# A change to a kernel

A Trainium2 kernel in raw Bass for eight cores. Each change is traced through the code before it is run; then its result is given, and at the end why.

## The inputs

The reference program's inputs, by name, type and shape, before any split over the cores:

~~~text
L0_attn_x: float32 [16, 2048, 1024]
L0_attn_conv_w: float32 [1024, 7]
L0_attn_norm1_w: float32 [1024]
L0_attn_norm2_w: float32 [1024]
L0_attn_Wdecay: float32 [1024, 1024]
L0_attn_bdecay: float32 [1024]
L0_attn_Wgate: float32 [1024, 1024]
L0_attn_bgate: float32 [1024]
L0_attn_state_scale: float32 []
L0_attn_Wk: float32 [1024, 256]
L0_attn_M: float32 [256, 256]
L0_attn_Wmem: float32 [256, 1024]
L0_attn_mem_scale: float32 []
L0_attn_Wc: float32 [3072, 1024]
L0_attn_bc: float32 [1024]
L0_attn_Wup: float32 [1024, 4096]
L0_attn_Wg: float32 [1024, 4096]
L0_attn_Wdown: float32 [4096, 1024]
L0_ffn_gate_W: float32 [1024, 8]
L0_ffn_W1: float32 [8, 1024, 512]
L0_ffn_b1: float32 [8, 512]
L0_ffn_W2: float32 [8, 512, 1024]
L0_ffn_b2: float32 [8, 1024]
L0_ffn_Ws1: float32 [1024, 512]
L0_ffn_bs1: float32 [512]
L0_ffn_Ws2: float32 [512, 1024]
L0_ffn_bs2: float32 [1024]
L0_ffn_route_scale: float32 []
~~~

## The kernel

This version passes the check below. Parts that the changes do not touch are left out, as marked.

~~~python
import numpy as np
from collections import Counter
from contextlib import ExitStack
import concourse.bass as bass
import concourse.mybir as mybir
from concourse.bass_utils import run_bass_kernel_spmd
F32 = mybir.dt.float32
BF16 = mybir.dt.bfloat16
I32 = mybir.dt.int32
AF = mybir.ActivationFunctionType
ALU = mybir.AluOpType
AX = mybir.AxisListType
P = 128
T = 2048
NSEQ = 2
D = 1024
# ... lines 17 to 19 left out
NTILE = T // P
# ... lines 21 to 23 left out
E = 8
H = 512
HP = 8
NT = NSEQ * NTILE
NB = NSEQ * NF
# ... lines 29 to 31 left out
KB = 1024
TJ = NTILE * 2 + 7
NJ = NSEQ * TJ
TJ4 = (TJ + 3) // 4 * 4
# ... lines 36 to 48 left out
    def wait_ge(self, sem, value):
        if value > self.seen.get(sem.name, 0):
            self.eng.wait_ge(sem, value)
            self.seen[sem.name] = value
# ... lines 53 to 57 left out
    def step(self, inst):
        self.n += 1
        inst.then_inc(self.sem, 1)
    def sync(self):
        if self.n:
            self.w.wait_ge(self.sem, self.n)
class Region:
    def __init__(self, nc, base):
        self.nc = nc
        self.at = base
    def take(self, name, shape, dt=F32):
        size = 2 if dt == BF16 else 4
        n = size * int(np.prod(shape[1:]))
        t = self.nc.alloc_sbuf_tensor_at(name, list(shape), dt, offset=self.at)
        self.at += (n + 31) // 32 * 32
        assert self.at <= 229344, (name, self.at)
        return t
def build():
    nc = bass.Bass("TRN2", target_bir_lowering=False)
    def din(name, shape, dt=F32):
        return nc.dram_tensor(name, list(shape), dt, kind="ExternalInput").ap()
    x_in = din("x", [NSEQ, T, D])
    y_out = nc.dram_tensor("y", [NSEQ, T, D], F32, kind="ExternalOutput").ap()
# ... lines 81 to 93 left out
    def scratch(name, shape, dt):
        return nc.dram_tensor(name, shape, dt, kind="Internal").ap()
    scr_w = scratch("scr_w", [NCH, P, 4096], BF16)
    scr_h2T = scratch("scr_h2T", [NB, P, DC, FT], BF16)
    scr_mix = scratch("scr_mix", [NSEQ, T, D], F32)
    scr_x1 = scratch("scr_x1", [NSEQ, T, D], F32)
# ... lines 100 to 106 stand in the diff
    tri_i = const("tri_i", np.triu(np.ones((P, P)), 1))
    pcol_i = const("pcol_i", np.arange(P).reshape(P, 1))
# ... lines 109 to 115 stand in the diff
        def sem(name):
            return es.enter_context(nc.semaphore(name))
        keep = Region(nc, SB0)
        eye_f = keep.take("eye_f", [P, P])
        at_eye = keep.at
        eye_b = keep.take("eye_b", [P, P], BF16)
        ones_b = keep.take("ones_b", [1, P], BF16)
        consts = keep.take("consts", [P, 8])
        n1w = keep.take("n1w", [P, DC]); n2w = keep.take("n2w", [P, DC])
        bd_c = keep.take("bdcol", [P, DC]); bg_c = keep.take("bgcol", [P, DC])
        cw_c = keep.take("cwcol", [P, DC * 7])
# ... lines 127 to 132 stand in the diff
        mvz = keep.take("mvz", [P, TPF, 2]); rz = keep.take("rz", [P, TPF])
        mvx = keep.take("mvx", [P, TPF, 2]); rx = keep.take("rx", [P, TPF])
        ve = keep.take("ve", [P, 2, TPF]); neghalf = keep.take("neghalf", [P, TPF])
        at_gt = keep.at
# ... lines 137 to 148 stand in the diff
        G2 = [keep.take(f"G2_{s}", [P, NTILE, 1]) for s in range(NSEQ)]
        SL1 = [keep.take(f"SL1_{s}", [P, NTILE], I32) for s in range(NSEQ)]
        SL2 = [keep.take(f"SL2_{s}", [P, NTILE], I32) for s in range(NSEQ)]
        TE = [keep.take(f"TE{s}", [P, TJ4], I32) for s in range(NSEQ)]
        GF = [keep.take(f"GF{s}", [P, NTILE, E + 1], BF16) for s in range(NSEQ)]
        mvo = keep.take("mvo", [P, 2, 2]); ro = keep.take("ro", [P, 2, 1]); nmo = keep.take("nmo", [P, 2, 1])
        top = keep.at
        ab = Region(nc, top)
        WdV = ab.take("WdV", [P, DC, D], BF16); WgV = ab.take("WgV", [P, DC, D], BF16)
        at_wk = ab.at
        WkV = ab.take("WkV", [P, DC, DM], BF16)
        diags = ab.take("diags", [P, DC * 7 * P], BF16)
        at_wc = ab.at
        Wc1V = ab.take("Wc1V", [P, DC, D], BF16); Wc2V = ab.take("Wc2V", [P, DC, D], BF16)
        at_y = ab.at
        YV = ab.take("YV", [P, 2, D], BF16)
        bcb = ab.take("bcb", [P, D])
        at_tmp = ab.at
# ... lines 167 to 185 left out
        ring = [rg.take(f"ring{i}", [P, 4096], BF16) for i in range(RING)]
# ... lines 187 to 207 left out
        rt = Region(nc, at_g)
        hsT = [rt.take(f"hsT{i}", [P, 4, FT], BF16) for i in range(4)]
        rt = Region(nc, at_s)
        xgT = [rt.take(f"xgT{i}", [P, DC, P], BF16) for i in range(2)]
        yev = [rt.take(f"yev{i}", [P, D]) for i in range(2)]
        Ws2V = rt.take("Ws2V", [P, 4, D], BF16)
        assert rt.at <= at_b
        rt = Region(nc, at_c)
        yb1 = [rt.take(f"yb1_{i}", [P, D]) for i in range(3)]
        yb2 = [rt.take(f"yb2_{i}", [P, D]) for i in range(2)]
        at_hg = rt.at
        hg = rt.take("hg", [P, H], BF16)
        hgT = rt.take("hgT", [P, 4, P], BF16)
        x1b = rt.take("x1b", [P, D])
        assert rt.at <= at_p
        yb1L = [Region(nc, page_at[3 + i]).take(f"yb1L_{i}", [P, D]) for i in range(5)]
        yb2L = [Region(nc, page_at[3 + i] + 4 * KB).take(f"yb2L_{i}", [P, D]) for i in range(5)]
        Ws1L = Region(nc, page_at[2]).take("Ws1L", [P, DC, H], BF16)
        xsL = [Region(nc, page_at[i]).take(f"xsL{i}", [P, DC, FT], BF16) for i in range(2)]
        x1L = [Region(nc, at_c + 4 * KB * i).take(f"x1L_{i}", [P, D]) for i in range(5)]
        xsP = Region(nc, page_at[4]).take("xsP", [P, DC, FT], BF16)
        rt = Region(nc, at_c)
        sc = rt.take("sc", [P, NTILE, E]); oh1 = rt.take("oh1", [P, NTILE, E]); oh2 = rt.take("oh2", [P, NTILE, E])
        t1 = rt.take("t1", [P, NTILE, E]); t2 = rt.take("t2", [P, NTILE, E])
        m1 = rt.take("m1", [P, NTILE, 1]); m2 = rt.take("m2", [P, NTILE, 1]); mx = rt.take("mx", [P, NTILE, 1])
        picks = rt.take("picks", [P, E, NTILE], BF16)
        rk = rt.take("rk", [P, 2, E * NTILE]); cum = rt.take("cum", [P, E, NTILE]); base = rt.take("base", [P, E, NTILE])
        over = rt.take("over", [P, E, NTILE]); nt = rt.take("nt", [P, E, 1]); incl = rt.take("incl", [P, E, 1])
        past = rt.take("past", [P, TJ4, E]); tj = rt.take("tj", [P, TJ4])
        assert rt.at <= at_c + 8 * KB
        rt = Region(nc, at_c)
        onp = rt.take("onp", [P, 2 * NTILE, P], BF16)
# ... lines 240 to 247 stand in the diff
            return pp[b // 2][:, (b % 2) * FT:(b % 2 + 1) * FT]
        def bankb(b, half_):
            return bank(b).bitcast(BF16)[:, half_ * FT:(half_ + 1) * FT]
        pairs = (pp[2], pp[3])
        def half(ap, hh):
            return ap[:, hh * FT:(hh + 1) * FT]
        def rows(dram, G):
            return dram[G // NTILE, (G % NTILE) * P:(G % NTILE + 1) * P, :]
# ... lines 256 to 266 left out
        x_land = [sem(f"x_land{i}") for i in range(8)]
# ... lines 268 to 289 left out
        xnT_acc = sem("xnT_acc"); xnT_ready = sem("xnT_ready"); xnT_ready_dve = sem("xnT_ready_dve"); xnT_out = sem("xnT_out")
        logit_acc = sem("logit_acc"); lg_ready = sem("lg_ready"); score_ready = sem("score_ready")
        picks_ready = sem("picks_ready"); gf_ready = sem("gf_ready")
        rank_acc = sem("rank_acc"); rank_copied = sem("rank_copied"); slots_ready = sem("slots_ready")
        ones_ready = sem("ones_ready"); tok_acc = sem("tok_acc"); tok_ready = sem("tok_ready")
        cast_e = sem("cast_e")
        w1_in = sem("w1_in"); w2_in = sem("w2_in")
        ws1_in = sem("ws1_in"); ws2_in = sem("ws2_in"); xs_in = [sem(f"xs_in{i}") for i in range(NF)]
# ... lines 298 to 300 left out
        t1_acc = sem("t1_acc"); xgT_ready = sem("xgT_ready"); h_acc = sem("h_acc"); gelu_ready = sem("gelu_ready")
        t2_acc = sem("t2_acc"); hgT_ready = sem("hgT_ready"); y_acc = sem("y_acc"); y_copied = sem("y_copied")
        y_st = [sem(f"y_st{i}") for i in range(2)]
        yb_in = [sem(f"yb_in{i}") for i in range(3)]; ybL_in = [sem(f"ybL_in{i}") for i in range(5)]
        sum1_ready = sem("sum1_ready"); sum2_ready = sem("sum2_ready"); varo_ready = sem("varo_ready")
        ro_ready = sem("ro_ready"); normed_ready = sem("normed_ready")
        x1b_in = sem("x1b_in")
        out_ready = sem("out_ready"); out_ready_pool = sem("out_ready_pool")
        y_out_done = [sem(f"y_out_done{i}") for i in range(3)]; y_out_doneL = [sem(f"y_out_doneL{i}") for i in range(5)]
# ... lines 310 to 314 left out
                w.wait_ge(down_acc, 32 * b + 4 * (r - 16) + 4)
        def x1_landed(w):
            for i in range(TPF):
                w.wait_ge(x1_out[i], 16 * NB)
# ... lines 319 to 331 stand in the diff
            if i < NTILE:
                return yb1[i % 3], yb2[i % 2], yb_in[i % 3], 32 * (i // 3 + 1)
            q = i - NTILE
            return yb1L[q % 5], yb2L[q % 5], ybL_in[q % 5], 32 * (q // 5 + 1)
        def sum_pair(i):
            return pp[3] if i < NTILE or i % 2 == 0 else pp[2]
        def sync_program(sp):
            w = Waits(sp)
            def load_x(G):
                sp.dma_start(out=xr[:, G % 8], in_=rows(x_in, G)).then_inc(x_land[G % 8], 16)
            def load_h2T(b):
# ... lines 343 to 348 left out
                if b == 1:
                    w.wait_ge(comb_acc, 2 * NT)
                sp.dma_start(out=h2Tin[b % 2][:], in_=scr_h2T[b]).then_inc(h2Tin_in[b % 2], 16)
            def load_chunk(n):
                if n < 4:
                    w.wait_ge(zz_acc, 2 * DC * NB)
                elif n < RING:
# ... lines 356 to 360 left out
                sp.dma_start(out=ring[n % RING][:], in_=scr_w[n % NCH]).then_inc(ring_in[n % RING], 16)
            for dst, src in ((eye_f[:], eye_i), (cw_c[:], cw_i)):
                sp.dma_start(out=dst, in_=src).then_inc(eye_in, 16)
            for tt in range(TPF):
                load_x(tt)
            for dst, src in ((n1w[:], n1w_i), (n2w[:], n2w_i), (bd_c[:], bd_i), (bg_c[:], bg_i), (sscol[:], ss_i),
                             (mscol[:], ms_i), (rscol[:], rs_i), (bcb[:], bc_i), (wrev[:, 0], wrev_i),
                             (mask[:], mask_i), (full[:, 0], full_i), (jrow[:, :, 0], jrow_i), (pcol[:], pcol_i), (bs1c[:], bs1_i)):
                sp.dma_start(out=dst, in_=src).then_inc(consts_in, 16)
            for tt in range(TPF):
                load_x(TPF + tt)
            for F in range(NB):
# ... lines 373 to 376 left out
                for G in range(F * TPF, (F + 1) * TPF):
                    w.wait_ge(mixed_ready, 2 * (G + 1))
                    sp.dma_start(out=rows(scr_mix, G), in_=xr[:, G % 8]).then_inc(mix_out[G % 8], 16)
# ... lines 380 to 385 left out
                sp.dma_start(out=scr_h2T[F], in_=h2Tst[:]).then_inc(h2T_out, 16)
            def load_page(i):
                w.wait_ge(cast_e, 16 * 18)
                sp.dma_start(out=page[i][:], in_=scr_e[i]).then_inc(w1_in if i < 8 else w2_in, 16)
            def load_xs(b, dst):
                w.wait_ge(xnT_out, 16 * (b + 1))
                sp.dma_start(out=dst, in_=scr_xnT[b]).then_inc(xs_in[b % NF], 16)
            def store_xnT(b):
# ... lines 394 to 396 left out
                sp.dma_start(out=scr_xnT[b], in_=xnT[:]).then_inc(xnT_out, 16)
            for b in range(NB):
                if b > 0:
                    load_h2T(b)
                for n in range(max(b * NCH, RING), (b + 1) * NCH):
# ... lines 402 to 407 left out
                    if b == NB - 1:
                        if r == 4:
                            w.wait_ge(tok_ready, 1)
                            sp.dma_start(out=Ws1V[:], in_=scr_e[16].rearrange("p (c n) -> p c n", c=DC)).then_inc(ws1_in, 16)
                        elif r in (6, 8):
                            load_xs((r - 6) // 2, xs[(r - 6) // 2][:])
                        elif r == 14:
                            w.wait_ge(gu_acc, 2 * FC * (NB - 1))
                            load_xs(2, xsP[:])
                        elif r == 21:
# ... lines 418 to 428 left out
            x1_landed(w)
            w.wait_ge(xn_ready, NT)
            w.wait_ge(x1_ready, NT)
            for i in range(13, 16):
                load_page(i)
            store_xnT(NB - 1)
# ... lines 435 to 453 stand in the diff
                if i in (NTILE, NTILE + TPF):
# ... lines 455 to 464 stand in the diff
            w = Waits(pool)
            own = Chain(w, pool_own)
            own.step(pool.memset(neghalf[:], -0.5))
            for h in range(2):
# ... lines 469 to 537 left out
            def gather_x(n):
                s = n // TJ
                w.wait_ge(tok_ready, s + 1)
# ... lines 541 to 543 left out
                pool.indirect_dma_start(
                    out=xg[n % NXG][:], out_offset=None, in_=scr_xn[s],
                    in_offset=bass.IndirectOffsetOnAxis(ap=TOK[s][:, n % TJ:n % TJ + 1], axis=0)
                ).then_inc(xg_in[n % NXG], 16)
            def after(b, tt, step):
                G = b * TPF + tt
# ... lines 550 to 554 left out
                elif step == 2:
                    w.wait_ge(x1_ready, G + 1)
                    pool.dma_start(out=rows(scr_x1, G), in_=zb[:, tt]).then_inc(x1_out[tt], 16)
                    if tt < 2:
                        pool.dma_start(out=xb[:, tt], in_=rows(x_in, G + 2)).then_inc(xres_in[tt], 16)
# ... lines 560 to 564 left out
                elif step == 4:
                    w.wait_ge(xn_ready, G + 1)
                    pool.dma_start(out=scr_xn[G // NTILE][(G % NTILE) * P:(G % NTILE + 1) * P, :], in_=xnr[:, tt]).then_inc(xnrow_out[tt], 16)
            for b in range(NB + 1):
# ... lines 569 to 573 left out
                for tt in range(TPF):
                    G = b * TPF + tt
                    if b:
                        w.wait_ge(x1_out[tt], 16 * b)
                    else:
                        w.wait_ge(h2_ready, NT)
                        for i in range(8):
                            w.wait_ge(mix_out[i], 16 * TPF)
                    pool.dma_start(out=zb[:, tt], in_=rows(scr_mix, G)).then_inc(mix_in[tt], 16)
                    if tt < 2:
                        pool.dma_start(out=xb[:, tt], in_=rows(x_in, G)).then_inc(xres_in[tt], 16)
                if b < 6:
                    for i in range(3 * b, 3 * b + 3):
                        cast_page(i)
# ... lines 588 to 613 stand in the diff
                own.step(pool.tensor_scalar_add(ro[:, sl], mvo[:, sl, 1:2], 1e-5))
                own.sync()
                own.step(pool.tensor_tensor(ro[:, sl], ro[:, sl], neghalf[:, 0:1], ALU.pow))
# ... lines 617 to 630 stand in the diff
                w.wait_ge(normed_ready, i + 1)
                x1_in(w, q)
                pool.tensor_tensor(y1[:], y1[:], x1L[q % 5][:], ALU.add).then_inc(out_ready_pool, 1)
# ... lines 634 to 659 stand in the diff
                for ci in range(2):
                    for tt in range(TPF):
                        c = 2 * p + ci
                        i = pe.transpose(bankb(b0, ci)[:, tt * P:(tt + 1) * P], src[:, tt, c * P:(c + 1) * P],
                                         eye_b[:])
                return i
            def turn_x(F):
                w.wait_ge(hn_ready, TPF * (F + 1))
                for p in range(4):
                    b0 = (2, 3, 0, 1)[p]
                    if F >= 2:
                        w.wait_ge(h2T_ready, DC * (F - 2) + 2 * p + 2)
                    elif F == 1:
                        w.wait_ge(sig_ready, 2 * DC)
                        w.wait_ge(Y_ready, 4)
                    turn_rows(hn, b0, p).then_inc(xT_acc, 1)
# ... lines 676 to 708 left out
            for F in range(NB):
# ... lines 710 to 745 left out
                for tt in range(TPF):
                    G = F * TPF + tt
                    pt = pairs[tt % 2]
# ... lines 749 to 772 left out
            def logits(b):
# ... lines 774 to 779 left out
                for tt in range(TPF):
                    for kc in range(DC):
                        i = pe.matmul(bank(7)[:, tt * E:(tt + 1) * E], xnT[:, kc, tt * P:(tt + 1) * P],
                                      gateW_b[:, kc, :], start=(kc == 0), stop=(kc == DC - 1))
                i.then_inc(logit_acc, 1)
            def rank(s, b0):
                w.wait_ge(picks_ready, s + 1)
                w.wait_ge(route_in, 64)
                for k, tab in enumerate((tri, ones_p)):
                    i = pe.matmul(bank(b0)[:, k * P:(k + 1) * P], tab[:], picks[:].rearrange("p e t -> p (e t)"),
                                  start=True, stop=True)
                i.then_inc(rank_acc, 1)
# ... lines 792 to 799 stand in the diff
            for b in range(NB):
                w.wait_ge(h2Tin_in[b % 2], 16 * (b // 2 + 1))
                src = h2Tin[b % 2]
                if b == NF + 1:
                    w.wait_ge(rank_copied, 1)
                for fc in range(FC):
# ... lines 806 to 808 left out
                    if b == NF + 2 and fc == 1:
                        w.wait_ge(tok_ready, 1)
                    for kind in range(2):
# ... lines 812 to 814 left out
                        for kc in range(DC):
                            i = pe.matmul(bank(2 * (fc % 2) + kind), wv[:, kc, (fc % 4) * P:(fc % 4 + 1) * P],
                                          src[:, kc, :], start=(kc == 0), stop=(kc == DC - 1))
                        i.then_inc(gu_acc, 1)
                    if b == 0 and fc == 3:
                        w.wait_ge(mixed_ready, 2 * NT)
# ... lines 821 to 867 left out
            def shared_out(i):
                pt = sum_pair(i)
                b, tt, t = i // TPF, i % TPF, i % 8
                w.wait_ge(ws2_in, 16)
# ... lines 872 to 875 left out
                elif i == NTILE + 1:
                    w.wait_ge(y_copied, 2 * NJ)
# ... lines 878 to 892 left out
            def hidden(n):
# ... lines 894 to 910 left out
                i.then_inc(h_acc, 1)
# ... lines 912 to 920 left out
            def expert_out(n):
                v = expert.pop(n)
                w.wait_ge(hgT_ready, n + 1)
                if n >= 1:
                    w.wait_ge(y_copied, 2 * n)
# ... lines 926 to 941 left out
            for n in range(NJ):
# ... lines 943 to 959 left out
                if n == TJ - 2:
                    w.wait_ge(tok_ready, 2)
# ... lines 962 to 977 left out
        def vector_program(v):
# ... lines 979 to 993 left out
            def row_stats(G):
                tt = G % TPF
                w.wait_ge(x_land[G % 8], 16 * (G // 8 + 1))
# ... lines 997 to 1006 left out
            def block_stats(F):
# ... lines 1008 to 1012 left out
                v.scalar_tensor_tensor(NMSc[:, s], mv[:, :, 0], -1.0, S1c[:, s],
                                       ALU.mult, ALU.mult).then_inc(stats_ready, 1)
            def decay(F, c):
# ... lines 1016 to 1028 left out
                v.tensor_tensor_scan(st_f[z][:], gt[z][:], dk[z][:, 1:], carC[:, c:c + 1],
                                     ALU.add, ALU.mult).then_inc(scan_ready, 1)
# ... lines 1031 to 1036 left out
            v.tensor_scalar_mul(n2w[:], n2w[:], float(np.sqrt(D))).then_inc(dve_setup, 1)
            for F in range(NB):
# ... lines 1039 to 1051 left out
                for tt in range(TPF):
                    G = F * TPF + tt
# ... lines 1054 to 1057 left out
                for tt in range(TPF):
                    G = F * TPF + tt
                    for hh in range(2):
                        w.wait_ge(comb_acc, 2 * G + hh + 1)
                        v.scalar_tensor_tensor(half(xr[:, G % 8], hh), half(pairs[tt % 2], hh), NMRc[:, G:G + 1],
                                               half(xr[:, G % 8], hh), ALU.add, ALU.add).then_inc(mixed_ready, 1)
            def finish(b, tt, step):
                G = b * TPF + tt
# ... lines 1066 to 1086 left out
                else:
# ... lines 1088 to 1092 left out
                    v.tensor_scalar(xnr[:, tt], zb[:, tt], mvx[:, tt, 0:1], rx[:, tt:tt + 1],
                                    ALU.subtract, ALU.mult).then_inc(xn_ready, 1)
            def take_logits(b):
                w.wait_ge(logit_acc, b + 1)
# ... lines 1097 to 1099 left out
                v.tensor_copy(lg[:, k:k + TPF, :].rearrange("p t e -> p (t e)"),
                              bank(7)[:, 0:TPF * E]).then_inc(lg_ready, 1)
            def spread(a, b_):
                return bass.broadcast_tensor_aps(a, b_)
# ... lines 1104 to 1121 left out
            def route(s, step):
# ... lines 1123 to 1127 left out
                elif step == 1:
                    own.step(v.scalar_tensor_tensor(t1[:], oh1[:], -1e30, sc[:], ALU.mult, ALU.add))
                    first_best(oh2, t1, m2)
                elif step == 2:
                    v.tensor_tensor(picks[:].rearrange("p e t -> p t e"), oh1[:], oh2[:],
                                    ALU.add).then_inc(picks_ready, 1)
# ... lines 1134 to 1139 left out
                elif step == 3:
                    own.step(v.tensor_tensor(t1[:], *spread(oh1[:], G1[s][:]), ALU.mult))
                    own.step(v.tensor_tensor(t2[:], *spread(oh2[:], G2[s][:]), ALU.mult))
                    own.sync()
                    v.tensor_add(GF[s][:, :, 0:E], t1[:], t2[:]).then_inc(gf_ready, 1)
                elif step == 4:
                    w.wait_ge(rank_acc, s + 1)
                    v.tensor_copy(rk[:].rearrange("p k n -> p (k n)"),
                                  bank(0 if s == 0 else 7)[:, 0:2 * P]).then_inc(rank_copied, 1)
                    w.wait_ge(rank_copied, s + 1)
# ... lines 1150 to 1156 stand in the diff
                    own.step(v.reduce_sum(nt[:, :, 0], over[:], axis=AX.X))
                    own.step(v.tensor_add(base[:].rearrange("p e t -> p (e t)"),
                                          base[:].rearrange("p e t -> p (e t)"), rk[:, 0]))
                elif step == 5:
                    own.step(v.tensor_tensor_scan(incl[:, :, 0], ones_p[:, 0:E], nt[:, :, 0], 0.0, ALU.mult, ALU.add))
                    own.sync()
                    own.step(v.tensor_tensor(nt[:], incl[:], nt[:], ALU.subtract))
                    own.step(v.tensor_tensor(past[:, :, 0:E - 1],
                                             *spread(incl[:, 0:E - 1].rearrange("p e o -> p o e"), jrow[:]), ALU.is_le))
                    own.sync()
                    a, b_ = spread(nt[:], base[:])
                    own.step(v.scalar_tensor_tensor(base[:], a, float(P), b_, ALU.mult, ALU.add))
                    own.step(v.reduce_sum(tj[:], past[:, :, 0:E - 1], axis=AX.X))
                elif step == 6:
                    slot_of(0, SL1[s], oh1)
                    slot_of(1, SL2[s], oh2)
                    v.tensor_copy(TE[s][:], tj[:]).then_inc(slots_ready, 1)
                elif step == 7:
                    own.step(v.tensor_scalar_mul(til[:, :, 0], slf[:].rearrange("p k t o -> p (k t o)"), 1.0 / P))
                    own.sync()
                    own.step(v.tensor_tensor(ge[:], *spread(til[:], jrow[:].rearrange("p j o -> p o j")), ALU.is_ge))
                elif step == 8:
                    own.step(v.reduce_sum(til[:, :, 0], ge[:], axis=AX.X))
                    own.sync()
# ... lines 1181 to 1194 stand in the diff
                    if step < ROUTE_STEPS - 1:
                        own.step(i)
                    else:
                        i.then_inc(ones_ready, 1)
# ... lines 1199 to 1209 stand in the diff
                    w.wait_ge(silu_ready, N + 1)
                    w.wait_ge(gu_acc, 2 * N + 2)
                    v.tensor_mul(gT[:, fc, :], slu[fc % 2][:], bank(2 * (fc % 2) + 1)).then_inc(ff_ready, 1)
                    if b and 1 <= fc <= 20:
# ... lines 1214 to 1219 left out
                for dh in range(2):
                    for tt in range(TPF):
                        w.wait_ge(mix_in[tt], 16 * (b + 1))
                        w.wait_ge(down_acc, 32 * b + 16 * dh + 12 + tt + 1)
                        v.tensor_add(half(zb[:, tt], dh), half(zb[:, tt], dh), bank(4 + tt)).then_inc(z_added, 1)
# ... lines 1225 to 1232 left out
            def take_in(n):
                w.wait_ge(t1_acc, n + 1)
                if n >= 2:
                    w.wait_ge(h_acc, n - 1)
                v.tensor_copy(xgT[n % 2][:].rearrange("p c n -> p (c n)"), bank(0).bitcast(BF16)).then_inc(xgT_ready, 1)
            def summed(i, step):
                s, t, sl = i // NTILE, i % NTILE, i % 2
                y1, y2, landed, count = sum_bufs(i)
                if step == 0:
                    w.wait_ge(landed, count)
                    for hh in range(2):
                        w.wait_ge(sh2_acc, 2 * i + hh + 1)
                        v.scalar_tensor_tensor(half(y1, hh), half(y1, hh), G1[s][:, t], half(sum_pair(i), hh),
                                               ALU.mult, ALU.add).then_inc(sum1_ready, 1)
                    w.wait_ge(sum1_ready, 2 * (i + 1))
                    v.scalar_tensor_tensor(y1[:], y2[:], G2[s][:, t], y1[:], ALU.mult, ALU.add).then_inc(sum2_ready, 1)
                elif step == 2:
                    w.wait_ge(normed_ready, i + 1)
                    if i < NTILE:
                        w.wait_ge(x1b_in, 16 * (i + 1))
# ... lines 1253 to 1257 left out
                    v.tensor_add(y1[:], y1[:], x1[:]).then_inc(out_ready, 1)
                else:
                    w.wait_ge(sum2_ready, i + 1)
                    for hh in range(2):
                        own.step(v.bn_stats(bns[:, sl, hh], half(y1, hh)))
# ... lines 1263 to 1267 left out
            for n in range(NJ):
                if n + 1 < NJ:
# ... lines 1270 to 1274 left out
                if n == 0:
                    for c in range(4, DC):
                        w.wait_ge(xnT_acc, 4 * (NB - 1) + c // 2 + 1)
                        w.wait_ge(xnT_out, 16 * (NB - 1))
# ... lines 1279 to 1281 left out
                if SUM_AT <= n < SUM_AT + 2 * NTILE:
                    summed((n - SUM_AT) // 2, (n - SUM_AT) % 2)
                if SUM_AT + 3 <= n and (n - SUM_AT) % 2:
                    summed((n - SUM_AT) // 2 - 1, 2)
# ... lines 1286 to 1292 stand in the diff
            w = Waits(s)
            own = Chain(w, act_own)
            n = Counter()
            def normed(F):
                for tt in range(TPF):
                    G = F * TPF + tt
# ... lines 1299 to 1341 left out
            for F in range(NB):
                for c in range(DC):
# ... lines 1344 to 1348 left out
                    s.activation(dk[z][:, 1:], bank(2 * z), AF.Sigmoid, bias=bd_c[:, c:c + 1]).then_inc(sig_ready, 1)
                    w.wait_ge(zz_acc, 2 * N + 2)
                    s.activation(gt[z][:], bank(2 * z + 1), AF.Sigmoid, bias=bg_c[:, c:c + 1]).then_inc(sig_ready, 1)
                    w.wait_ge(conv_acc, N + 1)
                    s.copy(locT[:, c], bank(4 + z)).then_inc(loc_ready, 1)
                    if c >= 2:
                        scaled_state(F, c - 2)
                for j in range(2):
                    w.wait_ge(k_acc, 2 * F + j + 1)
                    s.copy(kT[:, j], bank(j)).then_inc(kT_ready, 1)
                scaled_state(F, 6)
                if F == 0:
                    for p in range(4):
                        w.wait_ge(XT_acc, p + 1)
                        s.copy(XT[:, 2 * p:2 * p + 2, :].rearrange("p a b -> p (a b)"),
                               bank((2, 3, 0, 1)[p])).then_inc(XT_ready, 1)
# ... lines 1365 to 1378 left out
            def take_xn(b, c):
                w.wait_ge(xnT_acc, 4 * b + c // 2 + 1)
                if b:
                    w.wait_ge(xnT_out, 16 * b)
                s.copy(xnT[:, c], bankb(4 + c // 2, c % 2)).then_inc(xnT_ready, 1)
            def scores(q):
                w.wait_ge(lg_ready, NF * (q + 1))
                if q:
                    w.wait_ge(tok_ready, 1)
                    w.wait_ge(sh1_acc, 4 * NF)
                s.activation(sc[:], lg[:], AF.Sigmoid).then_inc(score_ready, 1)
            for b in range(NB):
                for fc in range(FC):
# ... lines 1392 to 1395 left out
                    s.activation(slu[fc % 2][:], bank(2 * (fc % 2)), AF.Silu).then_inc(silu_ready, 1)
# ... lines 1397 to 1407 left out
            def take_gates(q, h):
# ... lines 1409 to 1411 left out
                s.copy(GT[:], bank(2).bitcast(BF16)[0:E + 1, :]).then_inc(gt_ready, 1)
            def take_y(n):
                if n >= 2:
                    w.wait_ge(y_st[n % 2], 16 * (n // 2))
                if n == 0:
                    xnrows_landed(w, NB)
                for hh in range(2):
                    w.wait_ge(y_acc, 2 * n + hh + 1)
                    s.copy(half(yev[n % 2], hh), half(pp[2], hh)).then_inc(y_copied, 1)
# ... lines 1421 to 1425 left out
            def applied(i):
                sl = i % 2
                w.wait_ge(ro_ready, i + 1)
                w.wait_ge(sum2_ready, i + 1)
                y1 = sum_bufs(i)[0]
                s.activation(y1[:], y1[:], AF.Identity, bias=nmo[:, sl], scale=ro[:, sl]).then_inc(normed_ready, 1)
            for b in range(NF):
                take_shared(b)
            for n in range(NJ):
# ... lines 1435 to 1438 left out
                w.wait_ge(h_acc, n + 1)
                w.wait_ge(t2_acc, n)
                s.activation(hg[:], bank(1), AF.Gelu).then_inc(gelu_ready, 1)
# ... lines 1442 to 1454 left out
            s.dma_start(out=Ws1L[:], in_=scr_e[16].rearrange("p (c n) -> p c n", c=DC)).then_inc(ws1_in, 16)
            w.wait_ge(xnT_out, 16 * NB)
# ... lines 1457 to 1470 left out
        with nc.Block() as block:
            @block.sync
            def _(eng):
                sync_program(eng)
            @block.gpsimd
            def _(eng):
                gpsimd_program(eng)
            @block.tensor
            def _(eng):
                tensor_program(eng)
            @block.vector
            def _(eng):
                vector_program(eng)
            @block.scalar
            def _(eng):
# ... lines 1486 to 1492 left out
        return np.ascontiguousarray(a, dtype=f32)
# ... lines 1494 to 1533 left out
~~~

## The check

Each version is built for the chip and then run in the instruction-level simulator with its race detector on. The run must end, and the outputs must be finite and agree with the reference within bounds. A version can fail by a data race, a semaphore race, a deadlock, NaN or inf, wrong values, a read of memory that it has not written, or a refusal by the build. The simulator fills memory that was never written with NaN and refuses most reads of bytes that still belong to an earlier tile.

## Change 1, to the kernel above

~~~diff
--- before.py
+++ after.py
@@ -100,7 +100,7 @@
     scr_xn = [scratch(f"scr_xn{s}", [T, D], BF16) for s in range(NSEQ)]
     scr_xnT = scratch("scr_xnT", [NB, P, DC, FT], BF16)
     scr_e = scratch("scr_e", [18, P, 4096], BF16)
-    scr_y = [scratch(f"scr_y{s}", [TJ * P, D], F32) for s in range(NSEQ)]
+    scr_y = [scratch(f"scr_y{s}", [2 * T + TJ * P, D], F32) for s in range(NSEQ)]
     def const(name, a):
         return nc.inline_tensor(np.ascontiguousarray(a, dtype=np.float32), name).ap()
     eye_i = const("eye_i", np.eye(P))
@@ -109,7 +109,7 @@
     prow_i = const("prow_i", np.tile(np.arange(P) - P, (P, 1)))
     wrev_i = const("wrev_i", np.tile(np.arange(E, 0, -1), (P, 1)))
     mask_i = const("mask_i", np.tile(np.arange(E * NTILE) % NTILE > 0, (P, 1)))
-    full_i = const("full_i", np.tile(np.arange(NTILE) * P, (P, 1)))
+    full_i = const("full_i", np.tile(np.arange(2 * NTILE) * P, (P, 1)))
     jrow_i = const("jrow_i", np.tile(np.arange(TJ4), (P, 1)))
     es = ExitStack()
     with es:
@@ -127,6 +127,7 @@
         sscol = keep.take("sscol", [P, 1]); mscol = keep.take("mscol", [P, 1]); rscol = keep.take("rscol", [P, 1])
         bns = keep.take("bns", [P, TPF, 2, 6]); mv = keep.take("mv", [P, TPF, 2])
         carA = keep.take("carA", [P, DC]); carC = keep.take("carC", [P, DC])
+        at_st = keep.at
         S1c = keep.take("S1c", [P, NT]); R1c = keep.take("R1c", [P, NT])
         NMSc = keep.take("NMSc", [P, NT]); NMRc = keep.take("NMRc", [P, NT])
         SQc = keep.take("SQc", [P, NT]); R2c = keep.take("R2c", [P, NT])
@@ -137,12 +138,15 @@
         tri = keep.take("tri", [P, P], BF16); ones_p = keep.take("ones_p", [P, P], BF16)
         gateW_b = keep.take("gateW_b", [P, DC, E], BF16)
         wrev = keep.take("wrev", [P, 1, E]); mask = keep.take("mask", [P, E * NTILE])
-        full = keep.take("full", [P, 1, NTILE]); jrow = keep.take("jrow", [P, TJ4, 1])
+        full = keep.take("full", [P, 1, 2 * NTILE]); jrow = keep.take("jrow", [P, TJ4, 1])
         pcol = keep.take("pcol", [P, 1]); prow = keep.take("prow", [P, 1, P], BF16)
         lg = keep.take("lg", [P, NTILE, E])
         GT = Region(nc, at_gt).take("GT", [E + 1, 8 * P], BF16)
         assert at_gt + 2 * KB <= keep.at
         TOK = [keep.take(f"TOK{s}", [P, TJ], I32) for s in range(NSEQ)]
+        rt = Region(nc, at_st)
+        DST = [rt.take(f"DST{s}", [P, TJ], I32) for s in range(NSEQ)]
+        assert rt.at <= at_st + 4 * 4 * NT
         bs1c = keep.take("bs1c", [P, 4]); b2s = keep.take("b2s", [E + 1, D], BF16)
         b1z = keep.take("b1z", [P, H], BF16)
         G1 = [keep.take(f"G1_{s}", [P, NTILE, 1]) for s in range(NSEQ)]
@@ -240,8 +244,8 @@
         slf = rt.take("slf", [P, 2, NTILE, 1])
         til = rt.take("til", [P, 2 * NTILE, 1]); rem = rt.take("rem", [P, 2 * NTILE, 1])
         ge = rt.take("ge", [P, 2 * NTILE, TJ4], BF16)
-        ont = rt.take("ont", [P, 2, NTILE, 2, TJ], BF16)
-        tokf = rt.take("tokf", [P, TJ])
+        ont = rt.take("ont", [P, 2 * NTILE, 3, TJ], BF16)
+        dest = rt.take("dest", [P, TJ]); spare = rt.take("spare", [P, TJ]); held = rt.take("held", [P, TJ])
         assert rt.at <= at_hg
         pp = [es.enter_context(nc.psum_tensor(f"pp{i}", [P, 1024], F32)) for i in range(4)]
         def bank(b):
@@ -319,13 +323,11 @@
         def xnrows_landed(w, b):
             for i in range(TPF):
                 w.wait_ge(xnrow_out[i], 16 * b)
+        def by_dve(i):
+            return i < NTILE or i % 4 == 3
         def added(w, i):
-            if i < NTILE:
-                w.wait_ge(out_ready, i + 1)
-            elif i % 2:
-                w.wait_ge(out_ready, NTILE + (i - NTILE) // 2 + 1)
-            else:
-                w.wait_ge(out_ready_pool, (i - NTILE) // 2 + 1)
+            n = sum(by_dve(k) == by_dve(i) for k in range(i + 1))
+            w.wait_ge(out_ready if by_dve(i) else out_ready_pool, n)
         def x1_in(w, q):
             w.wait_ge(x_land[q % 5], 16 * (NT // 8 + q // 5 + 1))
         def sum_bufs(i):
@@ -435,19 +437,56 @@
             w.wait_ge(logit_acc, NB)
             w.wait_ge(xnT_out, 16 * NB)
             sp.dma_start(out=Ws2V[:], in_=scr_e[17].rearrange("p (c n) -> p c n", c=4)).then_inc(ws2_in, 16)
-            for n in range(NJ):
-                w.wait_ge(y_copied, 2 * (n + 1))
-                sp.dma_start(out=scr_y[n // TJ][(n % TJ) * P:(n % TJ + 1) * P, :], in_=yev[n % 2][:]).then_inc(y_st[n % 2], 16)
+            w.wait_ge(logit_acc, NB)
+            w.wait_ge(xnT_out, 16 * NB)
+            sp.dma_start(out=Ws2V[:], in_=scr_e[17].rearrange("p (c n) -> p c n", c=4)).then_inc(ws2_in, 16)
+            def load_sum(i):
+                s, t = i // NTILE, i % NTILE
+                y1, y2, landed, _ = sum_bufs(i)
+                last = (s + 1) * TJ
+                for k in range(2):
+                    w.wait_ge(y_st[k], 16 * ((last + 1 - k) // 2))
+                if s == 0:
+                    w.wait_ge(tok_ready, 2)
+                    if i >= 3:
+                        w.wait_ge(y_out_done[i % 3], 16 * (i // 3))
+                    if i >= 2:
+                        w.wait_ge(sum2_ready, i - 1)
+                else:
+                    w.wait_ge(h_acc, NJ)
+                    if t >= 5:
+                        w.wait_ge(y_out_doneL[t % 5], 16 * (t // 5))
+                for k, y in enumerate((y1, y2)):
+                    sp.dma_start(out=y[:], in_=scr_y[s][k * T + t * P:k * T + (t + 1) * P, :]).then_inc(landed, 16)
+            def load_x1(i):
+                if i < NTILE:
+                    if i:
+                        added(w, i - 1)
+                    sp.dma_start(out=x1b[:], in_=rows(scr_x1, i)).then_inc(x1b_in, 16)
+                else:
+                    q = i - NTILE
+                    if q >= 5:
+                        added(w, i - 5)
+                    sp.dma_start(out=x1L[q % 5][:], in_=rows(scr_x1, i)).then_inc(x_land[q % 5], 16)
+            def store_out(i):
+                added(w, i)
+                done = y_out_done[i % 3] if i < NTILE else y_out_doneL[(i - NTILE) % 5]
+                sp.dma_start(out=rows(y_out, i), in_=sum_bufs(i)[0][:]).then_inc(done, 16)
+            load_sum(0)
+            load_sum(1)
+            load_x1(0)
+            for i in range(NTILE):
+                if i + 2 < NTILE:
+                    load_sum(i + 2)
+                store_out(i)
+                if i + 1 < NTILE:
+                    load_x1(i + 1)
             w.wait_ge(h_acc, NJ)
             load_xs(5, xsL[1][:])
-            def load_x1(i):
-                q = i - NTILE
-                if q >= 5:
-                    added(w, i - 5)
-                sp.dma_start(out=x1L[q % 5][:], in_=rows(scr_x1, i)).then_inc(x_land[q % 5], 16)
             for i in range(3):
                 w.wait_ge(y_out_done[i], 16 * ((NTILE + 2 - i) // 3))
-            w.wait_ge(sum2_ready, NTILE)
+            for i in range(NTILE, NTILE + 5):
+                load_sum(i)
             for i in range(NTILE, NTILE + 5):
                 load_x1(i)
             for i in range(NTILE, NT):
@@ -455,10 +494,11 @@
                     b = i // TPF + 2
                     w.wait_ge(sh1_acc, 4 * (b - 1))
                     load_xs(b, xsL[b % 2][:])
-                added(w, i)
-                sp.dma_start(out=rows(y_out, i), in_=sum_bufs(i)[0][:]).then_inc(y_out_doneL[(i - NTILE) % 5], 16)
+                store_out(i)
                 if i + 5 < NT:
                     load_x1(i + 5)
+                if i > NTILE and i + 4 < NT:
+                    load_sum(i + 4)
             for i in range(5):
                 w.wait_ge(y_out_doneL[i], 16 * ((NTILE + 4 - i) // 5))
         def gpsimd_program(pool):
@@ -588,26 +628,12 @@
                 if b == NB - 1:
                     for n in range(NXG):
                         gather_x(n)
-            def load_sum(i):
-                s, t = i // NTILE, i % NTILE
-                y1, y2, landed, _ = sum_bufs(i)
-                last = (s + 1) * TJ
-                for k in range(2):
-                    w.wait_ge(y_st[k], 16 * ((last + 1 - k) // 2))
-                if s == 0:
-                    w.wait_ge(tok_ready, 2)
-                    if i >= 3:
-                        w.wait_ge(y_out_done[i % 3], 16 * (i // 3))
-                    if i >= 2:
-                        w.wait_ge(sum2_ready, i - 1)
-                else:
-                    w.wait_ge(h_acc, NJ)
-                    if t >= 5:
-                        w.wait_ge(y_out_doneL[t % 5], 16 * (t // 5))
-                for y, SL in ((y1, SL1), (y2, SL2)):
-                    pool.indirect_dma_start(out=y[:], out_offset=None, in_=scr_y[s],
-                                            in_offset=bass.IndirectOffsetOnAxis(ap=SL[s][:, t:t + 1], axis=0)
-                                            ).then_inc(landed, 16)
+            def scatter_y(n):
+                s = n // TJ
+                w.wait_ge(y_copied, 2 * (n + 1))
+                pool.indirect_dma_start(
+                    out=scr_y[s], out_offset=bass.IndirectOffsetOnAxis(ap=DST[s][:, n % TJ:n % TJ + 1], axis=0),
+                    in_=yev[n % 2][:], in_offset=None).then_inc(y_st[n % 2], 16)
             def sum_scale(i):
                 sl = i % 2
                 w.wait_ge(varo_ready, i + 1)
@@ -617,14 +643,6 @@
                 own.step(pool.tensor_scalar_mul(nmo[:, sl], mvo[:, sl, 0:1], -1.0))
                 own.sync()
                 pool.tensor_tensor(nmo[:, sl], nmo[:, sl], ro[:, sl], ALU.mult).then_inc(ro_ready, 1)
-            def load_x1(i):
-                x1_landed(w)
-                if i:
-                    w.wait_ge(out_ready, i)
-                pool.dma_start(out=x1b[:], in_=rows(scr_x1, i)).then_inc(x1b_in, 16)
-            def store_out(i):
-                added(w, i)
-                pool.dma_start(out=rows(y_out, i), in_=sum_bufs(i)[0][:]).then_inc(y_out_done[i % 3], 16)
             def add_x1(i):
                 q = i - NTILE
                 y1 = sum_bufs(i)[0]
@@ -634,26 +652,17 @@
             for n in range(NJ):
                 if n + NXG < NJ:
                     gather_x(n + NXG)
+                if n >= 2:
+                    scatter_y(n - 2)
                 i, odd = (n - SUM_AT) // 2, (n - SUM_AT) % 2
-                if -1 <= i < NTILE - 1 and not odd:
-                    load_sum(i + 1)
-                if 0 <= i <= NTILE and odd:
-                    if i < NTILE:
-                        sum_scale(i)
-                    if i >= 1:
-                        store_out(i - 1)
-                    if i < NTILE:
-                        load_x1(i)
-            for i in range(NTILE, NTILE + 4):
-                load_sum(i)
+                if 0 <= i < NTILE and odd:
+                    sum_scale(i)
+            scatter_y(NJ - 2)
+            scatter_y(NJ - 1)
             for i in range(NTILE, NT):
                 sum_scale(i)
-                if i > NTILE and i + 3 < NT:
-                    load_sum(i + 3)
-                if i % 2:
+                if i > NTILE and not by_dve(i - 1):
                     add_x1(i - 1)
-            for i in range(3):
-                w.wait_ge(y_out_done[i], 16 * ((NTILE + 2 - i) // 3))
         def tensor_program(pe):
             w = Waits(pe)
             def turn_rows(src, b0, p):
@@ -792,8 +801,7 @@
             def fill_slots(s, b0):
                 w.wait_ge(ones_ready, s + 1)
                 for kt in range(2 * NTILE):
-                    i = pe.matmul(bank(b0)[:, 0:2 * TJ], onp[:, kt],
-                                  ont[:, kt // NTILE, kt % NTILE].rearrange("p a j -> p (a j)"),
+                    i = pe.matmul(bank(b0)[:, 0:3 * TJ], onp[:, kt], ont[:, kt].rearrange("p a j -> p (a j)"),
                                   start=(kt == 0), stop=(kt == 2 * NTILE - 1))
                 i.then_inc(tok_acc, 1)
             w.wait_ge(h2T_ready, DC * (NB - 1))
@@ -1150,7 +1158,7 @@
                     own.step(v.tensor_tensor_scan(cum[:].rearrange("p e t -> p (e t)"), mask[:], rk[:, 1], 0.0,
                                                   ALU.mult, ALU.add))
                     own.sync()
-                    own.step(v.tensor_tensor(over[:], *spread(cum[:, :, NTILE - 1:NTILE], full[:]), ALU.is_gt))
+                    own.step(v.tensor_tensor(over[:], *spread(cum[:, :, NTILE - 1:NTILE], full[:, :, 0:NTILE]), ALU.is_gt))
                     own.step(v.tensor_tensor(base[:].rearrange("p e t -> p (e t)"),
                                              cum[:].rearrange("p e t -> p (e t)"), rk[:, 1], ALU.subtract))
                     own.sync()
@@ -1181,14 +1189,12 @@
                     own.step(v.scalar_tensor_tensor(rem[:, :, 0], til[:, :, 0], -float(P),
                                                     slf[:].rearrange("p k t o -> p (k t o)"), ALU.mult, ALU.add))
                 elif step == 9:
-                    own.step(v.tensor_tensor(ont[:, :, :, 0].rearrange("p k t j -> p (k t) j"),
-                                             ge[:, :, 0:TJ], ge[:, :, 1:TJ + 1], ALU.subtract))
-                    own.sync()
-                    own.step(v.tensor_scalar_mul(ont[:, :, :, 1], ont[:, :, :, 0], pcol[:]))
+                    own.step(v.tensor_tensor(ont[:, :, 2], ge[:, :, 0:TJ], ge[:, :, 1:TJ + 1], ALU.subtract))
+                    own.sync()
+                    own.step(v.tensor_scalar_mul(ont[:, :, 1], ont[:, :, 2], pcol[:]))
                 elif step == 10:
-                    for k in range(2):
-                        own.step(v.tensor_tensor(ont[:, k, :, 0], *spread(
-                            ont[:, k, :, 0], full[:].rearrange("p o t -> p t o")), ALU.mult))
+                    own.step(v.tensor_tensor(ont[:, :, 0], *spread(ont[:, :, 2], full[:].rearrange("p o t -> p t o")),
+                                             ALU.mult))
                 elif step < ROUTE_STEPS:
                     q = slice(8 * (step - 11), 8 * (step - 10))
                     i = v.tensor_tensor(onp[:, q], *spread(prow[:], rem[:, q]), ALU.is_equal)
@@ -1199,11 +1205,24 @@
                 else:
                     w.wait_ge(tok_acc, s + 1)
                     pt = bank(3 if s == 0 else 7)
-                    own.step(v.tensor_copy(tokf[:], pt[:, 0:TJ]))
-                    own.sync()
-                    own.step(v.tensor_tensor(tokf[:], tokf[:], pt[:, TJ:2 * TJ], ALU.add))
-                    own.sync()
-                    v.tensor_copy(TOK[s][:], tokf[:]).then_inc(tok_ready, 1)
+                    own.step(v.tensor_copy(dest[:], pt[:, 0:TJ]))
+                    own.step(v.tensor_scalar(spare[:], jrow[:, 0:TJ, 0], float(P), pcol[:], ALU.mult, ALU.add))
+                    own.sync()
+                    own.step(v.tensor_tensor(dest[:], dest[:], pt[:, TJ:2 * TJ], ALU.add))
+                    own.step(v.tensor_scalar_add(spare[:], spare[:], float(2 * T)))
+                    own.sync()
+                    own.step(v.tensor_scalar(held[:], dest[:], float(T), float(-T), ALU.is_ge, ALU.mult))
+                    own.step(v.tensor_copy(ge[:, 0, 0:TJ], pt[:, 2 * TJ:3 * TJ]))
+                    own.sync()
+                    own.step(v.tensor_tensor(held[:], held[:], dest[:], ALU.add))
+                    own.step(v.scalar_tensor_tensor(tj[:, 0:TJ], ge[:, 0, 0:TJ], -1.0, spare[:], ALU.mult, ALU.mult))
+                    own.sync()
+                    own.step(v.tensor_copy(TOK[s][:], held[:]))
+                    own.step(v.tensor_tensor(spare[:], spare[:], tj[:, 0:TJ], ALU.add))
+                    own.sync()
+                    own.step(v.tensor_tensor(dest[:], dest[:], spare[:], ALU.add))
+                    own.sync()
+                    v.tensor_copy(DST[s][:], dest[:]).then_inc(tok_ready, 1)
             for b in range(NB):
                 for fc in range(FC):
                     N = b * FC + fc
@@ -1286,7 +1305,7 @@
             for i in range(NTILE, NT):
                 summed(i, 0)
                 summed(i, 1)
-                if i > NTILE and i % 2 == 0:
+                if i > NTILE and by_dve(i - 1):
                     summed(i - 1, 2)
             summed(NT - 1, 2)
         def scalar_program(s):
~~~

### Trace

1. Hunks in order.
   - `scr_y` grows to 2T+TJ*P = 4096+4992 = 9088 rows per sequence.
   - `full_i`/`full` go from 16 to 32 columns.
   - `DST` is laid at `at_st`, over `S1c`, `R1c` and `NMSc`.
   - `ont` becomes [P,32,3,39]; `tokf` becomes `dest`, `spare`, `held`.
   - `added` counts through the new `by_dve`.
   - SP loses the `scr_y` stores, gains a repeated `Ws2V` block, and takes over `load_sum`, `load_x1` and `store_out`.
   - Pool gains `scatter_y` and loses the sum loads and stores.
   - `fill_slots` writes 117 PSUM columns.
   - Route steps 4, 9, 10 and the last are rewritten.
   - DVE's tail uses `by_dve`.

2. Space. `DST` takes 2 × 160 = 320 B (39*4 = 156, padded to 160); the assert allows 4*4*32 = 512. From `at_c`: `onp` 8192, `slf`/`til`/`rem` 384, `ge` 32*40*2 = 2560, `ont` 32*3*39*2 = 7488, three vectors 480. That sums to 19104. `at_hg` is five 4 KiB buffers above `at_c`, 20480, so the assert holds. `keep` grows by 64 B only.

3. PSUM. 3*39 = 117 fp32 columns, 468 B, lie within one bank. The accumulation is one group over 32 matmuls, `start=(kt == 0)`, and the last matmul increments `tok_acc`. The final route step waits `tok_acc` s+1 before copying `pt[:, 0:TJ]`. Each DVE instruction there takes at most one PSUM input, which the Trainium skill's PSUM page requires.

4. Are the slot numbers right? `ont[:, :, 2]` is the one-hot occupancy, `[:, :, 1]` is it times `pcol`, `[:, :, 0]` is it times `full`, up to 31*128 = 3968. Multiples of 128 with a factor up to 31 are exact in bf16. `dest` is therefore k*2048 + t*128 + p. For dest 2053, `held` = -2048 + 2053 = 5, the token. For an empty slot `dest` is 0, `spare` stays 4096 + 128j + p, and `tj` is 0, so `DST` is a unique spare row, at most 9087. For a filled slot `spare + tj` is 0. Destinations are unique and in bounds.

5. Does writing `tj` damage `onp`, which shares the bytes at `at_c`? PE's last read of `onp` is ahead of `tok_acc`, and DVE waits for that. Sequence 1's `scores` waits `tok_ready` 1, incremented after the last use of `tj`. Every dependent pair in the block has `own.sync()` between; the last copy, into `DST`, carries `tok_ready` and follows the `TOK` copy's sync. That concern is closed.

6. `DST` over the statistics: `NMSc` and `S1c` are written by DVE in the first phase; the routing writes come in the later phase, after PE's `mixed_ready` wait at b=0, fc=3. Some readers of `R1c` are in left-out lines, so nothing is charged here.

7. Scatter. Pool at n runs `scatter_y(n - 2)`: at n=2 it waits `y_copied` 2, at n=40 it waits 78 for tile 38, and after the loop tiles 76 and 77 wait 154 and 156. `take_y(n)` waits `y_st[n % 2]` at 16*(n//2), so `yev` reuse is guarded. ACT's `take_y(2)` needs scatter 0, which itself waits `y_copied` 2 and stands on Pool behind gathers that wait `t1_acc` up to 3; none of these needs `take_y(2)`, so there is no cycle. `DST` is readable because `gather_x` on the same engine waited `tok_ready`.

8. SP's sums. `load_sum(0)` waits `y_st` 320 and 304, which are 20 even and 19 odd tiles. Reads cover rows 0 to 4095, which every filled slot writes. The loop at i=1 loads sum 3, needing `y_out_done[0]` 16 from the store issued at i=0. `load_sum(i + 2)` needs `sum2_ready` i+1, which needs only earlier loads. `SUM_AT` is in a left-out line; no cycle follows from the printed lines.

9. Tail. `by_dve` takes i = 19, 23, 27, 31; DVE's loop adds 19, 23, 27 and the final call adds 31. Pool adds 16, 17, 18, 20 … 30, all before its loop ends at i=31. Counts match `added`. The removed `sum2_ready` NTILE wait is implied by the three `y_out_done` waits, as a stored output follows its sum.

10. The repeated block. The context already has `sp.dma_start(out=Ws2V[:], in_=scr_e[17]...).then_inc(ws2_in, 16)`, and the added lines issue it again. In between stand only `w.wait_ge(logit_acc, NB)` and `w.wait_ge(xnT_out, 16 * NB)`. `Waits.wait_ge` emits nothing when `value > self.seen` is false, so both vanish. Does the SP queue order the two writes? The Trainium skill's DMA page says two DMAs through one engine are not ordered, only the completion semaphore orders them, and no `ws2_in` wait lies between. Both write all of `Ws2V`, so this is a write-write overlap.

11. Does a reader also meet it? `shared_out` waits `w.wait_ge(ws2_in, 16)`, while `ws2_in` now runs to 32. With two DMAs in flight on one semaphore, 16 can be made of parts of both, as that page warns. PE may then read `Ws2V` while the second copy is still writing. The bytes are equal in both copies, so values would survive; the orderings are missing all the same. The ambiguous count of `ws2_in` is a second, later fault: the wait comes after both issues.

12. Weighing. Everything else traced holds. The repeated load is certain on every schedule: two adjacent DMAs write the same SBUF tile with no semaphore wait between them. The write overlap arises as the second DMA is issued, ahead of PE's wait on 16, so a data race is the forecast, with the semaphore race on `ws2_in` the nearest alternative.

Verdict before the run: it fails with a data race (chance of passing: 6 in 100).

### Result

The version failed with a data race.

~~~text
RaceCondition: Single-core race (core 0)
WRITE(Ws2V_178) without proper synchronization with prior op WRITE(Ws2V_178) that updates ws2_in to 16, but this WRITE only waited on ws2_in >= 0. Both are SDMA packets (numbered per (queue, engine) ring, over the whole run, in the order their producers registered them): prior is packets on HWDGE queue of SP (qSPDynamicHW) engines 0,1,2,3,4,5,6,7,8,9,10,11,12,13,14,15 (#317 on engine 0); current is packets on HWDGE queue of SP (qSPDynamicHW) engines 0,1,2,3,4,5,6,7,8,9,10,11,12,13,14,15 (#318 on engine 0): same ring (engine 0), but no packet from #317 up to (not including) #318 carries DMB or  [cut]
Prior Instruction I-870 :  SP DMACopy out=[dt.bfloat16@Ws2V_178_set:[[4096, 128], [1, 4096]]] in=[dt.bfloat16@scr_e_set+8912896:[[4096, 128], [1, 4096]]] queue=qSPDynamicHW mode=Copy oob_is_err=True cce_op=AluOpType.bypass single_packet=False ant_dge_precooked=True  update:S[ws2_in]+=16
Current Instruction I-871 :  SP DMACopy out=[dt.bfloat16@Ws2V_178_set:[[4096, 128], [1, 4096]]] in=[dt.bfloat16@scr_e_set+8912896:[[4096, 128], [1, 4096]]] queue=qSPDynamicHW mode=Copy oob_is_err=True cce_op=AluOpType.bypass single_packet=False ant_dge_precooked=True  update:S[ws2_in]+=16
~~~

## Trying a fix

Step 10 found it: I-870 and I-871 are the two `Ws2V` loads, the latter waiting only on `ws2_in` >= 0. The repair must leave one load, so that the count of 16 awaited by `shared_out` again means a landed tile. The ring detail is cut off.

~~~diff
--- before.py
+++ after.py
@@ -438,7 +438,4 @@
             w.wait_ge(xnT_out, 16 * NB)
             sp.dma_start(out=Ws2V[:], in_=scr_e[17].rearrange("p (c n) -> p c n", c=4)).then_inc(ws2_in, 16)
-            w.wait_ge(logit_acc, NB)
-            w.wait_ge(xnT_out, 16 * NB)
-            sp.dma_start(out=Ws2V[:], in_=scr_e[17].rearrange("p (c n) -> p c n", c=4)).then_inc(ws2_in, 16)
             def load_sum(i):
                 s, t = i // NTILE, i % NTILE
~~~

With one load left, `Ws2V` has one writer here and `ws2_in` ends at the 16 that `shared_out` awaits. The patch brings no new wait, byte or count. The risk lies in what the first race hid: the scatters into `scr_y`, `DST` over the statistics, and SP's new order of loads and stores. The printed counts close for each, and only left-out readers and `SUM_AT` remain open, so a pass is much the likelier. Chance of passing: 90 in 100.

The patched version passed the check.

The run confirms that the duplicate load was the fault and that no further one hid behind it in the simulator; the patched version was not run on a chip. The patch cures the fault: one writer of `Ws2V` remains. It gives up no overlap and no part of the change, and no other place needs mending. The scatter, `DST` and the moved loads passed together; no run tested any of them alone.

## Why change 1 failed

The rule comes from the Trainium skill's DMA page: two DMAs on one queue are not ordered in their writes, and only the full completion count orders them. Before the change a single load wrote `Ws2V` here, so its one count of 16 was enough for the reader.

On a chip both copies read the same `scr_e[17]` and write equal bytes, so their mutual order changes no value. The wait for 16 is another matter, since it may be met by parts of both, as that page warns for a shared semaphore. One engine may have given two counts while another has given none. The lagging engine's share of `Ws2V` may then not have landed from either copy when PE reads it, so wrong values are possible there. No run on a chip was made.

The trace in hindsight. The forecast was right. Step 10 decided it: it found the repeated DMA, saw that the cached waits emit nothing, and named the unordered write pair. Step 9 stands on recount: Pool's set has 12 members, and DVE's 19, 23, 27, 31 make 16 in all. Step 6 rested on left-out readers of `R1c`, and step 8 on the unprinted `SUM_AT`; the patched version, which keeps both places, settles these for the simulator. The second fault of step 11, `ws2_in` running to 32, is absent from the patched version, since one load gives 16. Step 11 is wrong that values would survive because the copies are equal: a count of 16 made of parts of both does not show that each engine's first copy has landed, so PE could read bytes that neither copy has written yet.

To carry over. When a change moves or inserts blocks beside an existing DMA, check whether the same load is now issued twice: a repeated `Waits.wait_ge` on an already seen value emits nothing, and one queue does not order the two writes.
